# A change to a kernel

A Trainium2 kernel in raw Bass. Each change is traced through the code before it is run; then its result is given, and at the end why.

## The inputs

From the reference program:

~~~python
kernel_name = 'mk_prb_d1_jaxref_r8_c1e1c4'
~~~

The reference program's inputs, by name, type and shape:

~~~text
L0_attn_x: float32 [4, 512, 128]
L0_attn_Wq: float32 [128, 128]
L0_attn_Wk: float32 [128, 128]
L0_attn_Wv: float32 [128, 128]
L0_attn_Wo: float32 [128, 128]
L0_attn_W_down_kv: float32 [128, 32]
L0_attn_W_up_k: float32 [32, 128]
L0_attn_W_up_v: float32 [32, 128]
L0_ffn_Wr: float32 [8, 128]
L0_ffn_br: float32 [8]
L0_ffn_W1: float32 [8, 512, 128]
L0_ffn_b1: float32 [8, 512]
L0_ffn_W2: float32 [8, 128, 512]
L0_ffn_b2: float32 [8, 128]
L0_ffn_ln_w: float32 [128]
L0_ffn_ln_b: float32 [128]
~~~

## The kernel

This version passes the check below. Parts that the changes do not touch are left out, as marked.

~~~python
import concourse.bass as bass
# ... lines 2 to 7 stand in the diff
P = 128
B, S, D = 4, 512, 128
HEADS, HD = 16, 8
LATENT = 32
EXPERTS, F = 8, 512
QT = S // P
TILES = B * QT
PAIRS = B * HEADS
FC = F // P
# ... lines 17 to 33 stand in the diff
        wlatT_sb = sb("wlatT_sb", [LATENT, D])
        wrec_sb = sb("wrec_sb", [D, 2, D])
        wr_sb = sb("wr_sb", [EXPERTS, D])
        wrT_sb = sb("wrT_sb", [D, EXPERTS])
        rows_sb = sb("rows_sb", [1, EXPERTS + 2 * D])
        rows_bc = sb("rows_bc", [P, EXPERTS + 2 * D])
        ones_row = sb("ones_row", [1, P])
# ... lines 41 to 51 stand in the diff
        std = sb("std", [P, TILES])
        rstd = sb("rstd", [P, TILES])
        newton = sb("newton", [P, 3, TILES])
        logits = sb("logits", [P, TILES, EXPERTS])
        rank = sb("rank", [P, TILES, EXPERTS])
        first = sb("first", [P, TILES, EXPERTS])
        second = sb("second", [P, TILES, EXPERTS])
# ... lines 59 to 83 stand in the diff
        x_in = [sem(f"x_in{b}") for b in range(B)]
# ... lines 85 to 91 stand in the diff
        xnT_psum, xnT_ready = sem("xnT_psum"), sem("xnT_ready")
        wT_psum, wT_ready = sem("wT_psum"), sem("wT_ready")
        proj_psum, qk_ready, v_ready, logits_ready = (
            sem(n) for n in ("proj_psum", "qk_ready", "v_ready", "logits_ready"))
        gap_ready, gap_exp = sem("gap_ready"), sem("gap_exp")
        scores_ready, scores_read, max_ready, probs_ready = (
            sem(n) for n in ("scores_ready", "scores_read", "max_ready", "probs_ready"))
        probsT_psum, probsT_ready, attn_psum, attn_read = (
# ... lines 100 to 114 stand in the diff
                sp.dma_start(x_sb[:, b * QT:(b + 1) * QT, :],
                             x[b].rearrange("(t p) d -> p t d", p=P)).then_inc(x_in[b], 16)
            for dst, src in ((ident[:], identity), (wk_sb[:], wk), (wv_sb[:], wv), (wq_sb[:], wq),
                             (wdown_sb[:], w_down), (wup_sb[:, 0, :], w_up_k), (wup_sb[:, 1, :], w_up_v),
                             (wr_sb[:], w_router), (wo_sb[:], wo),
# ... lines 120 to 154 stand in the diff
            nc.tensor.matmul(ps[:, 1, 0:EXPERTS + 2 * D], ones_row[:], rows_sb[:], start=True, stop=True).then_inc(prep_psum, 1)
            pe.wait_ge(kv_sum, 1)
            nc.tensor.transpose(ps[:, 2, 0:D], wk_sb[:], ident[:]).then_inc(prep_psum, 1)
# ... lines 158 to 164 stand in the diff
                pe.wait_ge(xn_ready, (b + 1) * QT)
# ... lines 166 to 171 stand in the diff
                if b:
# ... lines 173 to 179 stand in the diff
                    nc.tensor.matmul(ps[:, 6, t * D:(t + 1) * D], tile, wrec_sb[:, 1, :], start=True, stop=True)
                for t in range(QT):
# ... lines 182 to 190 stand in the diff
                    last = nc.tensor.transpose(ps[:, g % 4, c * P:(c + 1) * P],
                                               src[:, (g % EXPERTS) * FC + c, :], ident[:])
                last.then_inc(wT_psum, 1)
# ... lines 194 to 230 stand in the diff
            last.then_inc(cwT_psum, 1)
            pe.wait_ge(cwT_ready, 1)
            for g in range(4):
                for t in range(4):
                    last = nc.tensor.matmul(ps[:, g, t * D:(t + 1) * D], cwT[:, g * 4 + t, :], b2_sb[:], start=True, stop=True)
            last.then_inc(bias_psum, 1)
            pe.wait_ge(acc_ready, 1)
            with pe.Fori(0, B) as b:
                for e in range(EXPERTS):
                    for c in range(FC):
                        pe.wait_ge(hidden_ready, b * (EXPERTS * FC) + max(e - 1, 0) * FC + (c + 1 if e else 0))
                        nc.tensor.matmul(ps[:, c, :], w1T[:, e * FC + c, :], xnT[:, bass.ds(b * S, S)],
                                         start=True, stop=True).then_inc(hidden_psum, 1)
                    pe.wait_ge(hidden_ready, b * (EXPERTS * FC) + (e + 1) * FC)
                    pe.wait_ge(y_read, b * EXPERTS + max(e - 1, 0))
                    for c in range(FC):
                        for t in range(QT):
                            last = nc.tensor.matmul(ps[:, 4 + e % 2, t * D:(t + 1) * D],
                                                    hidden[:, e % 2, c, t * P:(t + 1) * P], w2T[:, e * FC + c, :],
                                                    start=(c == 0 and t == 0), stop=(c == FC - 1 and t == QT - 1),
                                                    skip_group_check=True)
                    last.then_inc(y_psum, 1)
# ... lines 253 to 259 stand in the diff
                pe.wait_ge(attnT_ready, b + 1)
                for t in range(QT):
                    last = nc.tensor.matmul(ps[:, 4 + b, t * D:(t + 1) * D], attnT[:, b * QT + t, :], wo_sb[:],
                                            start=True, stop=True)
                last.then_inc(wo_psum, 1)
        @block.scalar
        def _(act):
            act.wait_ge(var_ready, 1)
            nc.scalar.activation(std[:], newton[:, 0, :], ACT.Sqrt).then_inc(std_ready, 1)
            for b in range(B):
                act.wait_ge(xnT_psum, b + 1)
                nc.scalar.copy(xnT[:, b * S:(b + 1) * S], ps[:, b, :]).then_inc(xnT_ready, 1)
# ... lines 272 to 279 stand in the diff
                nc.scalar.copy(dst[:, (g % EXPERTS) * FC:(g % EXPERTS + 1) * FC, :],
# ... lines 281 to 295 stand in the diff
                    for c in range(FC):
                        act.wait_ge(hidden_psum, b * (EXPERTS * FC) + (e * FC + c + 1))
                        nc.scalar.activation(hidden[:, e % 2, c, :], ps[:, c, :], ACT.Gelu,
                                             bias=b1T_sb[:, e * FC + c:e * FC + c + 1]).then_inc(hidden_ready, 1)
            for b in range(B):
                act.wait_ge(attnT_psum, b + 1)
                nc.scalar.copy(attnT[:, b * QT:(b + 1) * QT, :], ps[:, b, :].rearrange("p (t f) -> p t f", t=QT)).then_inc(attnT_ready, 1)
            act.wait_ge(z_var, 1)
            nc.scalar.activation(std[:], newton[:, 0, :], ACT.Sqrt).then_inc(z_std, 1)
# ... lines 305 to 314 stand in the diff
                v.wait_ge(done, 1)
                then(nc.vector.reciprocal(rstd[:], std[:]))
                then(nc.vector.tensor_tensor(newton[:, 2, :], rstd[:], rstd[:], ALU.mult))
                then(nc.vector.tensor_tensor(newton[:, 2, :], newton[:, 2, :], newton[:, 0, :], ALU.mult))
# ... lines 319 to 324 stand in the diff
            for b in range(B):
                v.wait_ge(x_in[b], 16)
                for t in range(b * QT, (b + 1) * QT):
                    last = nc.vector.bn_stats(stats[:, t, :], x_sb[:, t, :])
            then(last)
            for t in range(TILES):
                last = nc.vector.bn_aggr(mv[:, t, :], stats[:, t, :])
            then(last)
            refine_rstd(mv[:, :, 1], 1e-5, None, var_ready, std_ready)
# ... lines 334 to 341 stand in the diff
            v.wait_ge(prep_psum, 2)
            nc.vector.tensor_copy(rows_bc[:], ps[:, 1, 0:EXPERTS + 2 * D]).then_inc(prep_copied, 1)
            v.wait_ge(prep_psum, 3)
            nc.vector.tensor_copy(wkvT_sb[:], ps[:, 2, 0:D]).then_inc(prep_copied, 1)
# ... lines 346 to 359 stand in the diff
                then(nc.vector.tensor_reduce(largest, values, AX.X, ALU.max))
                then(nc.vector.tensor_tensor(pick[:], values, largest.unsqueeze(2).to_broadcast([P, TILES, EXPERTS]), ALU.is_equal))
                then(nc.vector.tensor_tensor(pick[:], pick[:], rank[:], ALU.mult))
# ... lines 363 to 367 left out
            nc.vector.tensor_tensor(top[:, 4, :], top[:, 1, :], top[:, 0, :], ALU.subtract).then_inc(gap_ready, 1)
            v.wait_ge(gap_exp, 1)
            then(nc.vector.tensor_scalar(top[:, 6, :], top[:, 5, :], 1.0, None, ALU.add))
            then(nc.vector.reciprocal(top[:, 6, :], top[:, 6, :]))
            then(nc.vector.tensor_tensor(top[:, 7, :], top[:, 5, :], top[:, 6, :], ALU.mult))
# ... lines 373 to 403 stand in the diff
            v.wait_ge(acc_ready, 1)
            with v.Fori(0, B) as b:
                for e in range(EXPERTS):
                    v.wait_ge(y_psum, b * EXPERTS + (e + 1))
                    v.wait_ge(y_read, b * EXPERTS + e)
                    for t in range(QT):
                        tile = acc[:, bass.ds(b * QT + t, 1), :]
                        last = nc.vector.scalar_tensor_tensor(
                            tile, ps[:, 4 + e % 2, t * D:(t + 1) * D], cw[:, bass.ds(b * QT + t, 1), e], tile,
                            ALU.mult, ALU.add)
                    last.then_inc(y_read, 1)
            v.wait_ge(y_read, B * EXPERTS)
            for t in range(TILES):
                last = nc.vector.bn_stats(stats[:, t, :], acc[:, t, :])
            then(last)
            for t in range(TILES):
                last = nc.vector.bn_aggr(mv[:, t, :], stats[:, t, :])
            then(last)
            refine_rstd(mv[:, :, 1], 1e-12, None, z_var, z_std)
            for t in range(TILES):
                last = nc.vector.tensor_scalar(z[:, t, :], acc[:, t, :], mv[:, t, 0:1], rstd[:, t:t + 1],
                                               ALU.subtract, ALU.mult)
            then(last)
# ... lines 427 to 433 stand in the diff
                                        ALU.add).then_inc(out_ready, 1)
NAMES = ["L0_attn_x", "L0_attn_Wq", "L0_attn_Wk", "L0_attn_Wv", "L0_attn_Wo", "L0_attn_W_down_kv",
         "L0_attn_W_up_k", "L0_attn_W_up_v", "L0_ffn_Wr", "L0_ffn_br", "L0_ffn_W1", "L0_ffn_b1",
         "L0_ffn_W2", "L0_ffn_b2", "L0_ffn_ln_w", "L0_ffn_ln_b"]
def kernel(**inputs):
# ... lines 439 to 441 left out
    nc = bacc.Bacc("TRN2", target_bir_lowering=False, num_devices=1)
# ... lines 443 to 449 stand in the diff
    result = run_bass_kernel_spmd(nc, [arrays], core_ids=[0])
    return result.results[0]["out"]
~~~

## The check

Each version is built for the chip and then run in the instruction-level simulator with its race detector on. The run must end, and the outputs must be finite and agree with the reference within bounds. A version can fail by a data race, a semaphore race, a deadlock, NaN or inf, wrong values, a read of memory that it has not written, or a refusal by the build. The simulator fills memory that was never written with NaN and refuses most reads of bytes that still belong to an earlier tile. The race detector takes semaphore waits and drains, with what follows from them, as order. Queue order serves between TensorE's matmuls and transposes, except in the row-tile case below; on another engine it does not order a compute instruction's write after an earlier compute instruction's read, whatever the distance. It also counts as data races, when nothing orders them, two engines on one PSUM bank and 32-partition quadrant, reads included; two matmuls from different row tiles of one tiling mode into one bank and quadrant; and two Pool instructions in which different Q7 cores both read or both write the same 16 partitions, the cores being counted from each operand's start partition. A wait on an engine's compute instruction covers its earlier compute instructions. Most reads of SBUF or PSUM bytes last written under another tensor's name are refused, padding included.

## Change 1, to the kernel above

~~~diff
--- before.py
+++ after.py
@@ -2,6 +2,8 @@
 from concourse import mybir
 from contextlib import ExitStack
 fp32 = mybir.dt.float32
+bf16 = mybir.dt.bfloat16
+i32 = mybir.dt.int32
 ALU = mybir.AluOpType
 ACT = mybir.ActivationFunctionType
 AX = mybir.AxisListType
@@ -17,17 +19,26 @@
 CLAMP = 10000.0
 SCALE = 1.0 / (float(D) ** 0.5 + 1e-8)
 SLOTS = 2
+SAFE = 64.0
+GROUP = 4
+GROUPS = PAIRS // GROUP
+UNITS = 2 * PAIRS
+QUADS = UNITS // GROUP
+PARTS = 3
+PRODUCTS = [(0, 0), (0, 1), (1, 0), (0, 2), (2, 0), (1, 1)]
+VW = HD + 1
 def build(nc, x, wq, wk, wv, wo, w_down, w_up_k, w_up_v, w_router, b_router, w1, b1, w2, b2, ln_w, ln_b,
-          decay, identity, out):
+          decay, identity, fold, mend, head_ones, out):
     with ExitStack() as ctx:
         def sb(name, shape, dt=fp32):
             return ctx.enter_context(nc.sbuf_tensor(name, shape, dt))
         def sem(name):
             return ctx.enter_context(nc.semaphore(name))
         x_sb = sb("x_sb", [P, TILES, D])
-        xn = sb("xn", [P, TILES, D])
+        xn = x_sb
         xnT = sb("xnT", [D, TILES * P])
         wq_sb, wk_sb, wv_sb, wo_sb = (sb(n, [D, D]) for n in ("wq_sb", "wk_sb", "wv_sb", "wo_sb"))
+        wq_cols = sb("wq_cols", [D, D])
         wdown_sb = sb("wdown_sb", [D, LATENT])
         wup_sb = sb("wup_sb", [LATENT, 2, D])
         wkvT_sb = sb("wkvT_sb", [D, D])
@@ -41,11 +52,11 @@
         b1_sb = sb("b1_sb", [EXPERTS * FC, P])
         b1T_sb = sb("b1T_sb", [P, EXPERTS * FC])
         b2_sb = sb("b2_sb", [EXPERTS, D])
-        w1_sb = sb("w1_sb", [P, EXPERTS * FC, D])
-        w2_sb = sb("w2_sb", [D, EXPERTS * FC, P])
+        w_raw = sb("w_raw", [P, 2, EXPERTS * FC, P])
+        w1_sb, w2_sb = w_raw[:, 0], w_raw[:, 1]
+        probs_fast = w_raw[:].rearrange("p a b c -> p (a b c)").rearrange("p (q g n) -> p q g n", q=2, g=GROUP)
         w1T = sb("w1T", [D, EXPERTS * FC, P])
         w2T = sb("w2T", [P, EXPERTS * FC, D])
-        decay_sb = sb("decay_sb", [P, QT, S])
         ident = sb("ident", [P, P])
         stats = sb("stats", [P, TILES, 6])
         mv = sb("mv", [P, TILES, 2])
@@ -59,25 +70,49 @@
         pick = sb("pick", [P, TILES, EXPERTS])
         top = sb("top", [P, 8, TILES])
         cw = sb("cw", [P, TILES, EXPERTS])
-        cwT = sb("cwT", [EXPERTS, TILES, P])
         qT_sb = sb("qT_sb", [D, TILES * P])
         kT_sb = sb("kT_sb", [D, TILES * P])
-        v_sb = sb("v_sb", [P, PAIRS, QT, HD])
-        attn = sb("attn", [P, QT, PAIRS, HD])
-        q_head = sb("q_head", [HD, SLOTS, S])
-        k_head = sb("k_head", [HD, SLOTS, S])
-        clipped = sb("clipped", [P, SLOTS, S])
-        decayed = sb("decayed", [P, SLOTS, S])
+        v_sb = sb("v_sb", [P, TILES, HEADS, VW])
+        attn = qT_sb[:].rearrange("p (t h d) -> p t h d", t=TILES, h=HEADS)
+        fold_sb = sb("fold_sb", [P, 2, S])
+        mend_sb = [sb(f"mend_sb{half}", [P, 2, (2 * half + 2) * P]) for half in range(2)]
+        ones_f = sb("ones_f", [P, HEADS])
+        ones_b = sb("ones_b", [P, HEADS], bf16)
+        squares = sb("squares", [P, 2, S], bf16)
+        square_sums = sb("square_sums", [P, 2 * B])
+        finite = sb("finite", [P, 2 * B])
+        all_finite = sb("all_finite", [P, 1])
+        norm_max = sb("norm_max", [HEADS, B, 2])
+        bound = sb("bound", [HEADS, B])
+        bound_max = sb("bound_max", [HEADS, 1])
+        verdict = sb("verdict", [1, 4])
+        flag = sb("flag", [1, 1], i32)
+        folded = sb("folded", [P, S])
+        parts = sb("parts", [P, 2, PARTS, S], bf16)
+        out_heads = sb("out_heads", [P, S])
+        inv_fast = sb("inv_fast", [P, QT, GROUP, 1])
+        stacked = sb("stacked", [P, 2, 2, HEADS, S], bf16)
+        q_rows, k_rows = stacked[:, 0], stacked[:, 1]
+        words = stacked[:].rearrange("p a b h s -> p (a b h s)").bitcast(fp32)
+        spot = [0]
+        def over(n, size, part=P):
+            a = words[0:part, spot[0]:spot[0] + n * size].rearrange("p (n s) -> p n s", n=n)
+            spot[0] += n * size
+            return a
+        decay_sb = over(QT, S)
+        q_head, k_head = over(SLOTS, S, HD), over(SLOTS, S, HD)
+        clipped, decayed, probs, probsT = (over(SLOTS, S) for _ in range(4))
+        spot[0] = 0
+        hidden = over(2 * FC, S).rearrange("p (a c) s -> p a c s", a=2)
+        cwT = over(TILES, P, EXPERTS)
+        x_again = over(TILES, D)
+        z = over(TILES, D)
         row_max = sb("row_max", [P, SLOTS])
         neg_max = sb("neg_max", [P, SLOTS])
-        probs = sb("probs", [P, SLOTS, S])
         row_sum = sb("row_sum", [P, SLOTS])
         inv_sum = sb("inv_sum", [P, SLOTS])
-        probsT = sb("probsT", [P, SLOTS, S])
-        hidden = sb("hidden", [P, 2, FC, S])
-        acc = sb("acc", [P, TILES, D])
-        attnT = sb("attnT", [D, TILES, P])
-        z = qT_sb[:].rearrange("p (t d) -> p t d", t=TILES)
+        acc = xn
+        attnT = kT_sb[:].rearrange("p (t f) -> p t f", t=TILES)
         ps = ctx.enter_context(nc.psum_tensor("ps", [P, 8, 512], fp32))
         q_scr = nc.dram_tensor("q_scr", (PAIRS, HD, S), fp32, kind="Internal").ap()
         k_scr = nc.dram_tensor("k_scr", (PAIRS, HD, S), fp32, kind="Internal").ap()
@@ -85,7 +120,7 @@
         small_in, w1_in, w2_in, decay_in = sem("small_in"), sem("w1_in"), sem("w2_in"), sem("decay_in")
         scratch_out, stored = sem("scratch_out"), sem("stored")
         head_in = [sem(f"head_in{u}") for u in range(SLOTS)]
-        dve = sem("dve_step")
+        dve, gen_step = sem("dve_step"), sem("gen_step")
         ones_set, kv_sum, var_ready, std_ready, xn_ready = (
             sem(n) for n in ("ones_set", "kv_sum", "var_ready", "std_ready", "xn_ready"))
         prep_psum, prep_copied = sem("prep_psum"), sem("prep_copied")
@@ -100,15 +135,61 @@
             sem(n) for n in ("probsT_psum", "probsT_ready", "attn_psum", "attn_read"))
         cw_ready, cwT_psum, cwT_ready, bias_psum, acc_ready = (
             sem(n) for n in ("cw_ready", "cwT_psum", "cwT_ready", "bias_psum", "acc_ready"))
+        x_back = sem("x_back")
+        const_in, zeroed, v_ones = sem("const_in"), sem("zeroed"), sem("v_ones")
+        squares_ready, norms_psum, norms_read, checks_ready, checks_psum, flag_ready = (
+            sem(n) for n in ("squares_ready", "norms_psum", "norms_read", "checks_ready", "checks_psum", "flag_ready"))
+        parts_ready = sem("parts_ready")
+        rows_in = [sem(f"rows_in{u}") for u in range(2)]
+        pool_step = sem("pool_step")
+        fast_scores, fast_fixed, fast_probs, fast_used, fast_out, fast_heads, fast_outT, fast_done = (
+            sem(n) for n in ("fast_scores", "fast_fixed", "fast_probs", "fast_used", "fast_out", "fast_heads",
+                             "fast_outT", "fast_done"))
+        fast_step, after_step = sem("fast_step"), sem("after_step")
         hidden_psum, hidden_ready, y_psum, y_read = (
             sem(n) for n in ("hidden_psum", "hidden_ready", "y_psum", "y_read"))
         attnT_psum, attnT_ready, wo_psum, z_var, z_std, out_ready = (
             sem(n) for n in ("attnT_psum", "attnT_ready", "wo_psum", "z_var", "z_std", "out_ready"))
-        SMALL = 15
         w_groups = 2 * EXPERTS
         def head_rows(ap, b):
             return ap[:, b * S:(b + 1) * S]
+        def split(eng, waiter, then, b, sides):
+            waiter.wait_ge(const_in, 48)
+            for side in sides:
+                kept = (qT_sb, kT_sb)[side]
+                buf = folded[:]
+                waiter.wait_ge(qk_ready, 2 * b + side + 1)
+                if b:
+                    waiter.wait_ge(rows_in[(b - 1) % 2], len(PRODUCTS) * 2 * 16 * ((b - 1) // 2 + 1))
+                then(eng.tensor_tensor(buf, kept[:, b * S:(b + 1) * S], fold_sb[:, side, :], ALU.mult))
+                then(eng.tensor_copy(parts[:, side, 0, :], buf), parts_ready)
+                then(eng.tensor_tensor(buf, buf, parts[:, side, 0, :], ALU.subtract))
+                then(eng.tensor_copy(parts[:, side, 1, :], buf), parts_ready)
+                then(eng.tensor_tensor(parts[:, side, 2, :], buf, parts[:, side, 1, :],
+                                       ALU.subtract), parts_ready)
         block = ctx.enter_context(nc.Block())
+        @block.gpsimd
+        def _(pool):
+            steps = [0]
+            def then(ins, signal=None):
+                if signal is None:
+                    steps[0] += 1
+                    ins.then_inc(pool_step, 1)
+                    pool.wait_ge(pool_step, steps[0])
+                else:
+                    ins.then_inc(signal, 1)
+                    done[0] += 1
+                    pool.wait_ge(signal, done[0])
+            done = [2 * PARTS]
+            nc.gpsimd.memset(stacked[:], 0.0).then_inc(zeroed, 1)
+            nc.gpsimd.memset(v_sb[:, :, :, HD:VW], 1.0).then_inc(v_ones, 1)
+            pool.wait_ge(parts_ready, 2 * PARTS)
+            split(nc.gpsimd, pool, then, 1, (0, 1))
+            pool.wait_ge(flag_ready, 1)
+            fast = pool.value_load(flag[0:1, 0:1], min_val=0, max_val=1)
+            with pool.If(fast == 1):
+                for b in range(2, B):
+                    split(nc.gpsimd, pool, then, b, (0, 1))
         @block.sync
         def _(sp):
             for b in range(B):
@@ -120,35 +201,61 @@
                              (b1_sb[:], b1.rearrange("e (c p) -> (e c) p", p=P)), (b2_sb[:], b2),
                              (rows_sb[0:1, 0:EXPERTS], b_router.rearrange("(a n) -> a n", a=1)),
                              (rows_sb[0:1, EXPERTS:EXPERTS + D], ln_w.rearrange("(a n) -> a n", a=1)),
-                             (rows_sb[0:1, EXPERTS + D:], ln_b.rearrange("(a n) -> a n", a=1))):
+                             (rows_sb[0:1, EXPERTS + D:], ln_b.rearrange("(a n) -> a n", a=1)), (ones_f[:], head_ones)):
                 sp.dma_start(dst, src).then_inc(small_in, 16)
-            sp.dma_start(decay_sb[:], decay.rearrange("(t p) k -> p t k", p=P)).then_inc(decay_in, 16)
-            sp.dma_start(w1_sb[:], w1.rearrange("e (c p) h -> p (e c) h", p=P)).then_inc(w1_in, 16)
-            sp.dma_start(w2_sb[:].rearrange("p (e c) f -> p e (c f)", c=FC),
+            sp.dma_start(fold_sb[:], fold).then_inc(const_in, 16)
+            for half in range(2):
+                sp.dma_start(mend_sb[half][:], mend[2 * half * P:(2 * half + 2) * P, 0:(2 * half + 2) * P]
+                             .rearrange("(t p) q -> p t q", p=P)).then_inc(const_in, 16)
+            sp.dma_start(w1_sb, w1.rearrange("e (c p) h -> p (e c) h", p=P)).then_inc(w1_in, 16)
+            sp.dma_start(w2_sb.rearrange("p (e c) f -> p e (c f)", c=FC),
                          w2.rearrange("e h f -> h e f")).then_inc(w2_in, 16)
-            sp.wait_ge(qk_ready, 2 * B)
-            for sc, src in ((q_scr, qT_sb), (k_scr, kT_sb)):
-                for b in range(B):
-                    sp.dma_start(sc[b * HEADS:(b + 1) * HEADS].rearrange("h d s -> (h d) s"),
-                                 head_rows(src, b)).then_inc(scratch_out, 16)
-            sp.wait_ge(scratch_out, 2 * B * 16)
-            def load_head(pair, u):
-                sp.dma_start(q_head[:, u:u + 1, :], q_scr[bass.ds(pair, 1)].rearrange("a d s -> d a s")).then_inc(head_in[u], 16)
-                sp.dma_start(k_head[:, u:u + 1, :], k_scr[bass.ds(pair, 1)].rearrange("a d s -> d a s")).then_inc(head_in[u], 16)
-            for u in range(SLOTS):
-                load_head(u, u)
-            with sp.Fori(0, PAIRS // SLOTS - 1) as m:
-                n = m * SLOTS
+            sp.wait_ge(zeroed, 1)
+            def stack_rows(b):
+                for side in range(2):
+                    for part in range(PARTS):
+                        sp.wait_ge(parts_ready, (b * 2 + side) * PARTS + part + 1)
+                        for n, product in enumerate(PRODUCTS):
+                            if product[side] == part:
+                                sp.dma_start(stacked[n * HD:(n + 1) * HD, side, b % 2, :, :],
+                                             parts[:, side, part, :]).then_inc(rows_in[b % 2], 16)
+            stack_rows(0)
+            stack_rows(1)
+            sp.wait_ge(flag_ready, 1)
+            fast = sp.value_load(flag[0:1, 0:1], min_val=0, max_val=1)
+            for b in range(2):
+                sp.wait_ge(rows_in[b], len(PRODUCTS) * 2 * 16)
+            with sp.If(fast == 1):
+                for b in range(2, B):
+                    sp.wait_ge(fast_scores, (b - 1) * UNITS // B)
+                    stack_rows(b)
+            with sp.Else():
+                sp.dma_start(decay_sb, decay.rearrange("(t p) k -> p t k", p=P)).then_inc(decay_in, 16)
+                for sc, src in ((q_scr, qT_sb), (k_scr, kT_sb)):
+                    for b in range(B):
+                        sp.dma_start(sc[b * HEADS:(b + 1) * HEADS].rearrange("h d s -> d h s"),
+                                     head_rows(src, b)).then_inc(scratch_out, 16)
+                sp.wait_ge(scratch_out, 2 * B * 16)
+                def load_head(pair, u):
+                    sp.dma_start(q_head[:, u:u + 1, :], q_scr[bass.ds(pair, 1)].rearrange("a d s -> d a s")).then_inc(head_in[u], 16)
+                    sp.dma_start(k_head[:, u:u + 1, :], k_scr[bass.ds(pair, 1)].rearrange("a d s -> d a s")).then_inc(head_in[u], 16)
                 for u in range(SLOTS):
-                    sp.wait_ge(scores_ready, (n + (u + 1)) * QT)
-                    load_head(n + (SLOTS + u), u)
+                    load_head(u, u)
+                with sp.Fori(0, PAIRS // SLOTS - 1) as m:
+                    n = m * SLOTS
+                    for u in range(SLOTS):
+                        sp.wait_ge(scores_ready, (n + (u + 1)) * QT)
+                        load_head(n + (SLOTS + u), u)
+            sp.wait_ge(cwT_psum, 1)
+            for b in range(B):
+                sp.dma_start(x_again[:, b * QT:(b + 1) * QT, :], x[b].rearrange("(t p) d -> p t d", p=P)).then_inc(x_back, 16)
             for t in range(TILES):
                 sp.wait_ge(out_ready, t + 1)
                 sp.dma_start(out[t // QT, (t % QT) * P:(t % QT + 1) * P, :], z[:, t, :]).then_inc(stored, 16)
             sp.wait_ge(stored, TILES * 16)
         @block.tensor
         def _(pe):
-            pe.wait_ge(small_in, 14 * 16)
+            pe.wait_ge(small_in, 15 * 16)
             pe.wait_ge(ones_set, 1)
             nc.tensor.transpose(ps[:, 0, 0:EXPERTS], wr_sb[:], ident[0:EXPERTS, 0:EXPERTS])
             nc.tensor.transpose(ps[:, 0, 8:40], b1_sb[:], ident[0:32, 0:32]).then_inc(prep_psum, 1)
@@ -158,7 +265,7 @@
             pe.wait_ge(prep_copied, 3)
             nc.tensor.matmul(ps[0:LATENT, 3, 0:D], wdown_sb[:], wkvT_sb[:], start=True, stop=True).then_inc(prep_psum, 1)
             pe.wait_ge(prep_copied, 4)
-            nc.tensor.matmul(ps[:, 4, 0:2 * D], wlatT_sb[:], wup_sb[:].rearrange("l a d -> l (a d)"),
+            nc.tensor.matmul(ps[:, 5, 0:2 * D], wlatT_sb[:], wup_sb[:].rearrange("l a d -> l (a d)"),
                              start=True, stop=True).then_inc(prep_psum, 1)
             pe.wait_ge(prep_copied, 5)
             for b in range(B):
@@ -166,6 +273,13 @@
                 for t in range(QT):
                     last = nc.tensor.transpose(ps[:, b, t * P:(t + 1) * P], xn[:, b * QT + t, :], ident[:])
                 last.then_inc(xnT_psum, 1)
+            def norms(b):
+                pe.wait_ge(squares_ready, 2 * (b + 1))
+                if b:
+                    pe.wait_ge(norms_read, b)
+                for side in range(2):
+                    last = nc.tensor.matmul(ps[0:HEADS, side, :], ones_b[:], squares[:, side, :], start=True, stop=True)
+                last.then_inc(norms_psum, 1)
             for b in range(B):
                 tok = slice(b * S, (b + 1) * S)
                 pe.wait_ge(xnT_ready, b + 1)
@@ -173,7 +287,7 @@
                     pe.wait_ge(qk_ready, 2 * b)
                     pe.wait_ge(v_ready, b)
                     pe.wait_ge(logits_ready, b)
-                nc.tensor.matmul(ps[:, 4, :], wq_sb[:], xnT[:, tok], start=True, stop=True)
+                nc.tensor.matmul(ps[:, 4, :], wq_cols[:], xnT[:, tok], start=True, stop=True)
                 nc.tensor.matmul(ps[:, 5, :], wrec_sb[:, 0, :], xnT[:, tok], start=True, stop=True)
                 for t in range(QT):
                     tile = xnT[:, (b * QT + t) * P:(b * QT + t + 1) * P]
@@ -182,9 +296,18 @@
                     tile = xnT[:, (b * QT + t) * P:(b * QT + t + 1) * P]
                     last = nc.tensor.matmul(ps[:, 7, t * EXPERTS:(t + 1) * EXPERTS], tile, wrT_sb[:], start=True, stop=True)
                 last.then_inc(proj_psum, 1)
+                if b:
+                    norms(b - 1)
+            norms(B - 1)
+            pe.wait_ge(checks_ready, 1)
+            nc.tensor.transpose(ps[0:1, 2, 0:P], all_finite[:], ident[:])
+            nc.tensor.transpose(ps[0:1, 2, P:P + HEADS], bound_max[:], ident[0:HEADS, 0:HEADS]).then_inc(checks_psum, 1)
             for g in range(w_groups):
                 src, loaded = (w1_sb, w1_in) if g < EXPERTS else (w2_sb, w2_in)
                 pe.wait_ge(loaded, 16)
+                if g == 0:
+                    pe.wait_ge(norms_read, B)
+                    pe.wait_ge(flag_ready, 1)
                 if g >= 4:
                     pe.wait_ge(wT_ready, g - 3)
                 for c in range(FC):
@@ -194,37 +317,86 @@
             pe.wait_ge(wT_ready, w_groups)
             pe.wait_ge(qk_ready, 2 * B)
             pe.wait_ge(v_ready, B)
-            def scores(pair, u, t):
-                s = t % SLOTS
-                nc.tensor.matmul(ps[:, s, :], q_head[:, u, t * P:(t + 1) * P], k_head[:, u, :],
-                                 start=True, stop=True).then_inc(scores_ready, 1)
-            def transposes(s):
-                for k in range(QT):
-                    last = nc.tensor.transpose(ps[:, 2 + s, k * P:(k + 1) * P], probs[:, s, k * P:(k + 1) * P], ident[:])
-                last.then_inc(probsT_psum, 1)
-            def outputs(pair, s):
-                for k in range(QT):
-                    last = nc.tensor.matmul(ps[:, 4 + s, 0:HD], probsT[:, s, k * P:(k + 1) * P],
-                                            v_sb[:, bass.ds(pair, 1), k, :], start=(k == 0), stop=(k == QT - 1))
-                last.then_inc(attn_psum, 1)
-            with pe.Fori(0, PAIRS // SLOTS) as m:
-                n = m * SLOTS
-                for u in range(SLOTS):
-                    pe.wait_ge(head_in[u], (n * 16 + 32))
+            fast = pe.value_load(flag[0:1, 0:1], min_val=0, max_val=1)
+            with pe.If(fast == 1):
+                def scores(n):
+                    group, half, g = n // (2 * GROUP), n // GROUP % 2, n % GROUP
+                    b, h = divmod(group * GROUP + g, HEADS)
+                    if n % (UNITS // B) == 0:
+                        pe.wait_ge(rows_in[b % 2], (b // 2 + 1) * len(PRODUCTS) * 2 * 16)
+                    if n >= 2:
+                        pe.wait_ge(fast_probs, n - 1)
+                    for k in range(2):
+                        keys = (2 * half + k) * P
+                        last = nc.tensor.matmul(ps[:, 2 * (n % 2) + k, :], k_rows[:, b % 2, h, keys:keys + P],
+                                                q_rows[:, b % 2, h, :], start=True, stop=True)
+                    last.then_inc(fast_scores, 1)
+                def outputs(quad, k):
+                    group, half = divmod(quad, 2)
+                    tile = 2 * half + k
+                    if k == 0:
+                        pe.wait_ge(fast_probs, (quad + 1) * GROUP)
+                    if tile == 0 and group:
+                        pe.wait_ge(fast_heads, group)
+                    for g in range(GROUP):
+                        b, h = divmod(group * GROUP + g, HEADS)
+                        last = nc.tensor.matmul(ps[32 * g:32 * g + VW, 4, :], v_sb[:, b * QT + tile, h, :],
+                                                probs_fast[:, quad % 2, g, k * S:(k + 1) * S],
+                                                start=(tile == 0), stop=(tile == QT - 1))
+                    if k == 1:
+                        last.then_inc(fast_used, 1)
+                def turn(group):
+                    pe.wait_ge(fast_heads, group + 1)
+                    if group:
+                        pe.wait_ge(fast_done, group)
                     for t in range(QT):
-                        s = t % SLOTS
-                        step = (n + u) * QT + t
-                        if u or t >= SLOTS:
-                            pe.wait_ge(scores_read, step - 1)
-                        else:
-                            pe.wait_ge(scores_read, (n + u) * QT + (t - t % SLOTS))
-                        scores(n + u, u, t)
-                        pe.wait_ge(probs_ready, step + 1)
-                        transposes(s)
-                        pe.wait_ge(probsT_ready, step + 1)
-                        outputs(n + u, s)
+                        last = nc.tensor.transpose(ps[:, 5, t * P:(t + 1) * P], out_heads[:, t * P:(t + 1) * P], ident[:])
+                    last.then_inc(fast_outT, 1)
+                pe.wait_ge(v_ones, 1)
+                scores(0)
+                scores(1)
+                for n in range(2, UNITS + 4):
+                    if n < UNITS:
+                        scores(n)
+                    quad, at = divmod(n - 1 - GROUP, GROUP)
+                    if 0 <= quad < QUADS and at < 2:
+                        outputs(quad, at)
+                    if quad >= 1 and quad % 2 == 0 and at == 2:
+                        turn(quad // 2 - 1)
+                turn(GROUPS - 1)
+                pe.wait_ge(fast_done, GROUPS)
+            with pe.Else():
+                def scores(pair, u, t):
+                    s = t % SLOTS
+                    nc.tensor.matmul(ps[:, s, :], q_head[:, u, t * P:(t + 1) * P], k_head[:, u, :],
+                                     start=True, stop=True).then_inc(scores_ready, 1)
+                def transposes(s):
+                    for k in range(QT):
+                        last = nc.tensor.transpose(ps[:, 2 + s, k * P:(k + 1) * P], probs[:, s, k * P:(k + 1) * P], ident[:])
+                    last.then_inc(probsT_psum, 1)
+                def outputs(b, h, s):
+                    for k in range(QT):
+                        last = nc.tensor.matmul(ps[:, 4 + s, 0:HD], probsT[:, s, k * P:(k + 1) * P],
+                                                v_sb[:, bass.ds(b * QT + k, 1), bass.ds(h, 1), 0:HD], start=(k == 0), stop=(k == QT - 1))
+                    last.then_inc(attn_psum, 1)
+                with pe.Fori(0, B) as b, pe.Fori(0, HEADS // SLOTS) as m:
+                    n = b * HEADS + m * SLOTS
+                    for u in range(SLOTS):
+                        pe.wait_ge(head_in[u], (n * 16 + 32))
+                        for t in range(QT):
+                            s = t % SLOTS
+                            step = (n + u) * QT + t
+                            if u or t >= SLOTS:
+                                pe.wait_ge(scores_read, step - 1)
+                            else:
+                                pe.wait_ge(scores_read, (n + u) * QT + (t - t % SLOTS))
+                            scores(n + u, u, t)
+                            pe.wait_ge(probs_ready, step + 1)
+                            transposes(s)
+                            pe.wait_ge(probsT_ready, step + 1)
+                            outputs(b, m * SLOTS + u, s)
+                pe.wait_ge(attn_read, PAIRS * QT)
             pe.wait_ge(cw_ready, 1)
-            pe.wait_ge(attn_read, PAIRS * QT)
             for g in range(4):
                 for t in range(4):
                     last = nc.tensor.transpose(ps[0:EXPERTS, g, t * P:(t + 1) * P], cw[:, g * 4 + t, :], ident[:])
@@ -253,7 +425,7 @@
             for b in range(B):
                 for t in range(QT):
                     last = nc.tensor.transpose(ps[:, b, t * P:(t + 1) * P],
-                                               attn[:, t, b * HEADS:(b + 1) * HEADS, :].rearrange("p h d -> p (h d)"), ident[:])
+                                               attn[:, b * QT + t, :, :].rearrange("p h d -> p (h d)"), ident[:])
                 last.then_inc(attnT_psum, 1)
             pe.wait_ge(y_read, B * EXPERTS)
             for b in range(B):
@@ -272,8 +444,12 @@
             for b in range(B):
                 tok = slice(b * S, (b + 1) * S)
                 act.wait_ge(proj_psum, b + 1)
-                nc.scalar.mul(qT_sb[:, tok], ps[:, 4, :], SCALE).then_inc(qk_ready, 1)
-                nc.scalar.copy(kT_sb[:, tok], ps[:, 5, :]).then_inc(qk_ready, 1)
+                if b:
+                    act.wait_ge(norms_psum, b)
+                for side, (kept, scale) in enumerate(((qT_sb, SCALE), (kT_sb, 1.0))):
+                    nc.scalar.activation(squares[:, side, :], ps[:, 4 + side, :], ACT.Square, scale=scale,
+                                         accum_out=square_sums[:, 2 * b + side:2 * b + side + 1]).then_inc(squares_ready, 1)
+                    nc.scalar.mul(kept[:, tok], ps[:, 4 + side, :], scale).then_inc(qk_ready, 1)
             for g in range(0, w_groups):
                 dst = w1T if g < EXPERTS else w2T
                 act.wait_ge(wT_psum, g + 1)
@@ -281,15 +457,26 @@
                                ps[:, g % 4, :].rearrange("p (c f) -> p c f", c=FC)).then_inc(wT_ready, 1)
             act.wait_ge(gap_ready, 1)
             nc.scalar.activation(top[:, 5, :], top[:, 4, :], ACT.Exp).then_inc(gap_exp, 1)
-            with act.Fori(0, PAIRS) as n:
-                for t in range(QT):
-                    s = t % SLOTS
-                    step = n * QT + t
-                    act.wait_ge(max_ready, step + 1)
-                    nc.scalar.activation(probs[:, s, :], decayed[:, s, :], ACT.Exp, bias=neg_max[:, s:s + 1],
-                                         accum_out=row_sum[:, s:s + 1]).then_inc(probs_ready, 1)
-                    act.wait_ge(probsT_psum, step + 1)
-                    nc.scalar.copy(probsT[:, s, :], ps[:, 2 + s, :]).then_inc(probsT_ready, 1)
+            act.wait_ge(flag_ready, 1)
+            fast = act.value_load(flag[0:1, 0:1], min_val=0, max_val=1)
+            with act.If(fast == 1):
+                for n in range(UNITS):
+                    quad, g = divmod(n, GROUP)
+                    act.wait_ge(fast_fixed, n + 1)
+                    if quad >= 2 and g == 0:
+                        act.wait_ge(fast_used, quad - 1)
+                    nc.scalar.activation(probs_fast[:, quad % 2, g, :].rearrange("p (k q) -> p k q", k=2),
+                                         ps[:, 2 * (n % 2):2 * (n % 2) + 2, :], ACT.Exp).then_inc(fast_probs, 1)
+            with act.Else():
+                with act.Fori(0, PAIRS) as n:
+                    for t in range(QT):
+                        s = t % SLOTS
+                        step = n * QT + t
+                        act.wait_ge(max_ready, step + 1)
+                        nc.scalar.activation(probs[:, s, :], decayed[:, s, :], ACT.Exp, bias=neg_max[:, s:s + 1],
+                                             accum_out=row_sum[:, s:s + 1]).then_inc(probs_ready, 1)
+                        act.wait_ge(probsT_psum, step + 1)
+                        nc.scalar.copy(probsT[:, s, :], ps[:, 2 + s, :]).then_inc(probsT_ready, 1)
             with act.Fori(0, B) as b:
                 for e in range(EXPERTS):
                     act.wait_ge(y_psum, b * EXPERTS + max(e - 1, 0))
@@ -305,10 +492,16 @@
         @block.vector
         def _(v):
             steps = [0]
-            def then(ins, n=1):
-                steps[0] += 1
-                ins.then_inc(dve, 1)
-                v.wait_ge(dve, steps[0])
+            split_done = [0]
+            def then(ins, signal=None):
+                if signal is None:
+                    steps[0] += 1
+                    ins.then_inc(dve, 1)
+                    v.wait_ge(dve, steps[0])
+                else:
+                    ins.then_inc(signal, 1)
+                    split_done[0] += 1
+                    v.wait_ge(signal, split_done[0])
             def refine_rstd(var, eps, waits, signal, done):
                 then(nc.vector.tensor_scalar(newton[:, 0, :], var, eps, None, ALU.add))
                 nc.vector.tensor_copy(newton[:, 1, :], newton[:, 0, :]).then_inc(signal, 1)
@@ -319,6 +512,7 @@
                 then(nc.vector.tensor_scalar(newton[:, 2, :], newton[:, 2, :], -0.5, 1.5, ALU.mult, ALU.add))
                 then(nc.vector.tensor_tensor(rstd[:], rstd[:], newton[:, 2, :], ALU.mult))
             nc.vector.memset(ones_row[:], 1.0).then_inc(ones_set, 1)
+            then(nc.vector.memset(ps[:, 4, :], 0.0))
             for e in range(EXPERTS):
                 last = nc.vector.memset(rank[:, :, e:e + 1], float(EXPERTS - e))
             then(last)
@@ -334,8 +528,11 @@
             for t in range(TILES):
                 nc.vector.tensor_scalar(xn[:, t, :], x_sb[:, t, :], mv[:, t, 0:1], rstd[:, t:t + 1],
                                         ALU.subtract, ALU.mult).then_inc(xn_ready, 1)
-            v.wait_ge(small_in, 14 * 16)
+            v.wait_ge(small_in, 15 * 16)
             nc.vector.tensor_tensor(wk_sb[:], wk_sb[:], wv_sb[:], ALU.add).then_inc(kv_sum, 1)
+            then(nc.vector.tensor_copy(wq_cols[:].rearrange("p (d h) -> p d h", h=HEADS),
+                                       wq_sb[:].rearrange("p (h d) -> p d h", d=HD)))
+            then(nc.vector.tensor_copy(ones_b[:], ones_f[:]))
             v.wait_ge(prep_psum, 1)
             nc.vector.tensor_copy(wrT_sb[:], ps[:, 0, 0:EXPERTS])
             nc.vector.tensor_copy(b1T_sb[:], ps[:, 0, 8:40]).then_inc(prep_copied, 1)
@@ -346,14 +543,37 @@
             v.wait_ge(prep_psum, 4)
             nc.vector.tensor_copy(wlatT_sb[:], ps[0:LATENT, 3, 0:D]).then_inc(prep_copied, 1)
             v.wait_ge(prep_psum, 5)
-            nc.vector.tensor_copy(wrec_sb[:], ps[:, 4, 0:2 * D].rearrange("p (a d) -> p a d", a=2)).then_inc(prep_copied, 1)
+            then(nc.vector.tensor_copy(wrec_sb[:, 0, :].rearrange("p (d h) -> p d h", h=HEADS),
+                                       ps[:, 5, 0:D].rearrange("p (h d) -> p d h", d=HD)))
+            nc.vector.tensor_copy(wrec_sb[:, 1, :], ps[:, 5, D:2 * D]).then_inc(prep_copied, 1)
+            def norm_maxima(b):
+                v.wait_ge(norms_psum, b + 1)
+                nc.vector.tensor_reduce(norm_max[:, b, :], ps[0:HEADS, 0:2, :], AX.X, ALU.max).then_inc(norms_read, 1)
+            def check_range():
+                v.wait_ge(squares_ready, 2 * B)
+                then(nc.vector.tensor_scalar(finite[:], square_sums[:], 1e30, None, ALU.is_le))
+                v.wait_ge(norms_read, B)
+                then(nc.vector.tensor_reduce(all_finite[:], finite[:], AX.X, ALU.min))
+                then(nc.vector.tensor_tensor(bound[:], norm_max[:, :, 0], norm_max[:, :, 1], ALU.mult))
+                nc.vector.tensor_reduce(bound_max[:], bound[:], AX.X, ALU.max).then_inc(checks_ready, 1)
+                v.wait_ge(checks_psum, 1)
+                then(nc.vector.tensor_reduce(verdict[:, 0:1], ps[0:1, 2, 0:P], AX.X, ALU.min))
+                then(nc.vector.tensor_reduce(verdict[:, 1:2], ps[0:1, 2, P:P + HEADS], AX.X, ALU.max))
+                then(nc.vector.tensor_scalar(verdict[:, 2:3], verdict[:, 1:2], SAFE * SAFE, None, ALU.is_le))
+                nc.vector.tensor_tensor(flag[:], verdict[:, 2:3], verdict[:, 0:1], ALU.mult).then_inc(flag_ready, 1)
             for b in range(B):
                 v.wait_ge(proj_psum, b + 1)
-                nc.vector.tensor_copy(v_sb[:, b * HEADS:(b + 1) * HEADS, :, :],
-                                      ps[:, 6, :].rearrange("p (k h d) -> p h k d", k=QT, h=HEADS)).then_inc(v_ready, 1)
+                nc.vector.tensor_copy(v_sb[:, b * QT:(b + 1) * QT, :, 0:HD],
+                                      ps[:, 6, :].rearrange("p (k h d) -> p k h d", k=QT, h=HEADS)).then_inc(v_ready, 1)
                 nc.vector.tensor_tensor(logits[:, b * QT:(b + 1) * QT, :],
                                         ps[:, 7, 0:QT * EXPERTS].rearrange("p (t e) -> p t e", t=QT),
                                         rows_bc[:, None, 0:EXPERTS].to_broadcast([P, QT, EXPERTS]), ALU.add).then_inc(logits_ready, 1)
+                if b:
+                    norm_maxima(b - 1)
+                if b == 0:
+                    split(nc.vector, v, then, 0, (0, 1))
+            norm_maxima(B - 1)
+            check_range()
             v.wait_ge(logits_ready, B)
             def top_one(values, largest, onehot):
                 ranks = top[:, 2, :]
@@ -373,31 +593,64 @@
             then(nc.vector.tensor_tensor(first[:], first[:], top[:, 6, :].unsqueeze(2).to_broadcast([P, TILES, EXPERTS]), ALU.mult))
             then(nc.vector.tensor_tensor(second[:], second[:], top[:, 7, :].unsqueeze(2).to_broadcast([P, TILES, EXPERTS]), ALU.mult))
             nc.vector.tensor_tensor(cw[:], first[:], second[:], ALU.add).then_inc(cw_ready, 1)
-            v.wait_ge(decay_in, 16)
-            base = steps[0]
-            LOOP = 3
-            with v.Fori(0, PAIRS) as n:
-                for t in range(QT):
-                    s = t % SLOTS
-                    step = n * QT + t
-                    v.wait_ge(scores_ready, step + 1)
-                    nc.vector.tensor_scalar(clipped[:, s, :], ps[:, s, :], CLAMP, -CLAMP, ALU.min, ALU.max).then_inc(scores_read, 1)
-                    v.wait_ge(scores_read, step + 1)
-                    v.wait_ge(probs_ready, n * QT + max(t - 1, 0))
-                    nc.vector.tensor_tensor(decayed[:, s, :], clipped[:, s, :], decay_sb[:, t, :], ALU.mult).then_inc(dve, 1)
-                    v.wait_ge(dve, step * LOOP + (base + 1))
-                    nc.vector.tensor_reduce(row_max[:, s:s + 1], decayed[:, s, :], AX.X, ALU.max).then_inc(dve, 1)
-                    v.wait_ge(dve, step * LOOP + (base + 2))
-                    nc.vector.tensor_scalar(neg_max[:, s:s + 1], row_max[:, s:s + 1], -1.0, None, ALU.mult).then_inc(max_ready, 1)
-                    v.wait_ge(probs_ready, step + 1)
-                    nc.vector.reciprocal(inv_sum[:, s:s + 1], row_sum[:, s:s + 1]).then_inc(dve, 1)
-                    v.wait_ge(dve, step * LOOP + (base + 3))
-                    v.wait_ge(attn_psum, step + 1)
-                    nc.vector.tensor_scalar(attn[:, t, bass.ds(n, 1), :], ps[:, 4 + s, 0:HD].unsqueeze(1), inv_sum[:, s:s + 1], None,
-                                            ALU.mult).then_inc(attn_read, 1)
-            steps[0] = base + LOOP * PAIRS * QT
+            v.wait_ge(flag_ready, 1)
+            fast = v.value_load(flag[0:1, 0:1], min_val=0, max_val=1)
+            with v.If(fast == 1):
+                v.wait_ge(const_in, 48)
+                def heads(group):
+                    v.wait_ge(fast_used, 2 * (group + 1))
+                    if group:
+                        v.wait_ge(fast_outT, group)
+                    nc.vector.tensor_copy(out_heads[:], ps[:, 4, :]).then_inc(fast_heads, 1)
+                def normalise(group):
+                    b, h = divmod(group * GROUP, HEADS)
+                    v.wait_ge(fast_outT, group + 1)
+                    if group:
+                        v.wait_ge(fast_done, group)
+                    turned = ps[:, 5, :].rearrange("p (t g w) -> p t g w", t=QT, g=GROUP)
+                    nc.vector.reciprocal(inv_fast[:], turned[:, :, :, HD:VW]).then_inc(fast_step, 1)
+                    v.wait_ge(fast_step, group + 1)
+                    nc.vector.tensor_tensor(attn[:, b * QT:(b + 1) * QT, h:h + GROUP, :], turned[:, :, :, 0:HD],
+                                            inv_fast[:].to_broadcast([P, QT, GROUP, HD]), ALU.mult).then_inc(fast_done, 1)
+                for n in range(UNITS + 2 * GROUP):
+                    if n < UNITS:
+                        half = n // GROUP % 2
+                        wide = (2 * half + 2) * P
+                        scores = ps[:, 2 * (n % 2):2 * (n % 2) + 2, 0:wide]
+                        v.wait_ge(fast_scores, n + 1)
+                        nc.vector.tensor_tensor(scores, scores, mend_sb[half][:],
+                                                ALU.mult).then_inc(fast_fixed, 1)
+                    group, at = divmod(n - 2 * GROUP, 2 * GROUP)
+                    if group >= 0 and at == 3:
+                        heads(group)
+                    if group >= 0 and at == 6:
+                        normalise(group)
+            with v.Else():
+                v.wait_ge(decay_in, 16)
+                base = 0
+                LOOP = 3
+                with v.Fori(0, B) as b, v.Fori(0, HEADS) as h:
+                    n = b * HEADS + h
+                    for t in range(QT):
+                        s = t % SLOTS
+                        step = n * QT + t
+                        v.wait_ge(scores_ready, step + 1)
+                        nc.vector.tensor_scalar(clipped[:, s, :], ps[:, s, :], CLAMP, -CLAMP, ALU.min, ALU.max).then_inc(scores_read, 1)
+                        v.wait_ge(scores_read, step + 1)
+                        v.wait_ge(probs_ready, n * QT + max(t - 1, 0))
+                        nc.vector.tensor_tensor(decayed[:, s, :], clipped[:, s, :], decay_sb[:, t, :], ALU.mult).then_inc(gen_step, 1)
+                        v.wait_ge(gen_step, step * LOOP + (base + 1))
+                        nc.vector.tensor_reduce(row_max[:, s:s + 1], decayed[:, s, :], AX.X, ALU.max).then_inc(gen_step, 1)
+                        v.wait_ge(gen_step, step * LOOP + (base + 2))
+                        nc.vector.tensor_scalar(neg_max[:, s:s + 1], row_max[:, s:s + 1], -1.0, None, ALU.mult).then_inc(max_ready, 1)
+                        v.wait_ge(probs_ready, step + 1)
+                        nc.vector.reciprocal(inv_sum[:, s:s + 1], row_sum[:, s:s + 1]).then_inc(gen_step, 1)
+                        v.wait_ge(gen_step, step * LOOP + (base + 3))
+                        v.wait_ge(attn_psum, step + 1)
+                        nc.vector.tensor_scalar(attn[:, bass.ds(b * QT + t, 1), bass.ds(h, 1), :], ps[:, 4 + s, 0:HD].unsqueeze(1).unsqueeze(1), inv_sum[:, s:s + 1], None,
+                                                ALU.mult).then_inc(attn_read, 1)
             v.wait_ge(cwT_psum, 1)
-            then(nc.vector.tensor_copy(cwT[:].rearrange("e t p -> e (t p)"), ps[0:EXPERTS, 0:4, :].rearrange("e g p -> e (g p)")))
+            then(nc.vector.tensor_copy(cwT.rearrange("e t p -> e (t p)"), ps[0:EXPERTS, 0:4, :].rearrange("e g p -> e (g p)")))
             nc.vector.tensor_copy(top[:, 3, :], top[:, 2, :]).then_inc(cwT_ready, 1)
             v.wait_ge(bias_psum, 1)
             nc.vector.tensor_tensor(acc[:], ps[:, 0:4, :].rearrange("p g (t d) -> p (g t) d", t=4), xn[:], ALU.add).then_inc(acc_ready, 1)
@@ -427,7 +680,8 @@
             wide = lambda a: rows_bc[:, None, EXPERTS + a * D:EXPERTS + (a + 1) * D].to_broadcast([P, TILES, D])
             then(nc.vector.tensor_tensor(z, z, wide(0), ALU.mult))
             then(nc.vector.tensor_tensor(z, z, wide(1), ALU.add))
-            then(nc.vector.tensor_tensor(z, z, x_sb[:], ALU.add))
+            v.wait_ge(x_back, B * 16)
+            then(nc.vector.tensor_tensor(z, z, x_again, ALU.add))
             v.wait_ge(wo_psum, B)
             for t in range(TILES):
                 nc.vector.tensor_tensor(z[:, t, :], ps[:, 4 + t // QT, (t % QT) * D:(t % QT + 1) * D], z[:, t, :],
@@ -443,7 +697,14 @@
     arrays = {name: np.ascontiguousarray(inputs[name]) for name in NAMES}
     at = np.arange(S, dtype=np.float32)
     arrays["decay"] = np.exp(np.float32(-0.01 * 0.01) * np.abs(at[:, None] - at[None, :])).astype(np.float32)
+    rate = 0.01 * 0.01
+    place = np.arange(S, dtype=np.float64)
+    arrays["fold"] = np.ascontiguousarray(np.broadcast_to(
+        np.stack([np.exp(-rate * place), np.exp(rate * place)]).astype(np.float32), (P, 2, S)))
+    arrays["mend"] = np.exp(-2 * rate * np.maximum(place[:, None] - place[None, :], 0)).astype(np.float32)
+    arrays["head_ones"] = np.tile(np.eye(HEADS, dtype=np.float32), (HD, 1))
     arrays["identity"] = np.eye(P, dtype=np.float32)
+    arrays = {n: arrays[n] for n in NAMES + ["decay", "identity", "fold", "mend", "head_ones"]}
     aps = [nc.dram_tensor(n, a.shape, mybir.dt.from_np(a.dtype), kind="ExternalInput").ap() for n, a in arrays.items()]
     out = nc.dram_tensor("out", (B, S, D), fp32, kind="ExternalOutput").ap()
     build(nc, *aps, out)
~~~

### Trace

1. The diff in order.
- Header: adds bf16/i32, UNITS=128, QUADS=32, GROUPS=16, PARTS=3, six PRODUCTS.
- Buffers: `xn = x_sb`, `acc = xn`; `attn` views qT_sb, `attnT` views kT_sb, `probs_fast` views w_raw; the general path's scratch, hidden, cwT, x_again and z view `stacked`.
- Semaphores: parts_ready, rows_in[2], flag_ready, fast_*, gen_step, x_back and others.
- Pool: memsets, splits b=1..3. Sync: constants, `stack_rows`, If/Else, x reload.
- Tensor: prep in bank 5, norms in banks 0/1, checks in bank 2, fast attention in banks 0-5.
- Scalar: Square with accumulation, fast Exp. Vector: wq_cols, checks, mend multiply, heads, normalise.
- Host: fold, mend, head_ones.

2. Space is near the limit. Up to b2_sb the tensors take 26464 bytes. w_raw adds 32768 and w1T/w2T 32768, giving 92000. From ident to cw comes to 96928, and qT/kT reach 113312. v_sb (9216) gives 122528, fold 126624, mend 132768, ones 132864, squares 134912, the small check tensors 135052, folded 137100, parts 143244, out_heads 145292, inv_fast 145356, stacked 210892, row statistics 210924. The same sum for the old version is 211136. Padding the eight small check tensors to 32 bytes adds 116. The total stays below the old one and below about 208 KiB.

3. Do the overlays stay inside `stacked`? It holds 16384 fp32 words. The general path uses 2048+2048+4096 = 8192. The later set uses 4096+2048+2048+2048 = 10240. Both fit under one tensor name.

4. Input counts: the small loads are 14 plus ones_f, and both waits say `15 * 16`. const_in gets fold plus two mends, 48. x_back gets four DMAs, 64. These agree.

5. Splits. Vector raises parts_ready to 6, waiting after each instruction. Pool starts after `pool.wait_ge(parts_ready, 2 * PARTS)` with `done = [2 * PARTS]`, so the increments are never mixed. Is parts[] overwritten under a DMA? Each side issues six DMAs, so one batch adds 12*16 = 192. Batch 1 waits rows_in[0] >= 192, batch 2 rows_in[1] >= 192, batch 3 rows_in[0] >= 384. The waits are full counts, as the Trainium skill's DMA page requires, and no later round can issue before them: round 2 needs parts made after the wait. `folded` passes from Vector to Pool under parts_ready 6.

6. wq_cols and `wrec_sb[:, 0, :]` use (d h) columns, so the source row is d*16+h. The destination slice [8,16,512] walks the same order as [128,512]. Each side keeps a legal partition dim of its own. The two shapes differ in rank with equal element counts; the Trainium skill does not say whether the builder takes this. It remains a small doubt. Products give partitions 0..47; the rest are zero from the memset, ordered by `sp.wait_ge(zeroed, 1)`.

7. Reuse of stacked: batch 2 waits fast_scores >= 32, which is batch 0's 32 units; batch 3 waits 64. Tensor's unit 64 waits rows_in[0] >= 384. Closed.

8. Norms. norms(0) writes banks 0/1 after squares_ready 2, which Scalar reaches only after all its xnT copies, so the banks are free. Scalar at b=1 waits proj_psum 2, then norms_psum 1; Tensor issues norms(0) right after proj(1), so no cycle. norms(1) waits norms_read 1, which Vector gives in its b=1 trip. head_ones row d*16+h selects h. The checks use bank 2, and weight transposes wait flag_ready, after the verdict reads.

9. Fast loop, first trips. scores(0), scores(1) fill banks 0-1 and 2-3. Vector multiplies, fast_fixed n+1; Scalar exponentiates, fast_probs n+1. scores(2) waits fast_probs 1, which frees banks 0-1 for both engines, since Scalar had waited on fast_fixed. n=5: outputs(0,0) waits fast_probs 4. n=10: outputs(1,1) makes fast_used 2.

10. Can Vector and Tensor block each other? Vector's n=11 runs heads(0), needing fast_used 2, given at Tensor n=10. Tensor n=13 waits fast_heads 1, already reachable. Vector n=14 runs normalise(0), waiting fast_outT 1. Tensor n=15 needs fast_probs 14, units 0..13, all fixed, then turn(0). It proceeds. Middle: heads(1) at n=19 needs fast_used 4, from Tensor n=18. End: heads(15) at 131 needs fast_used 32, from Tensor n=130; turn(15) follows, normalise(15) at 134.

11. probs_fast: unit 8 waits fast_used 1, unit 12 fast_used 2, so each half is read before rewriting. Its first write follows wT_psum 16, when w_raw has been read.

12. Bank 4: four outputs at partitions 0, 32, 64, 96 with 9 rows. The PSUM page gives zero regions per bank and quadrant, so the four open groups do not clear each other. `tensor_copy(out_heads[:], ps[:, 4, :])` also reads rows never given by outputs; these hold the q projection, finite, and land in unused transpose columns. out_heads is rewritten after fast_outT, inv_fast after fast_done.

13. Values: fold gives exp(-r(i-j)); mend multiplies exp(-2r(j-i)) where key exceeds query. For half 0 queries above 255 need factor 1, so width 256 suffices. The product of the squared norms <= 64*64 bounds scores by 64, so Exp without a maximum stays finite and clipping is idle. Three bf16 parts with six products keep near-fp32 precision.

14. Aliases. normalise writes batch b's columns of qT after that batch's split was loaded through rows_in. attnT writes kT later still. xn in place follows the waited bn_stats. cwT, x_again and z follow the end of attention through cwT_psum; in Else, clipped and decayed were read under gen_step and probs_ready. Else starts decay's DMA after rows_in[0] and rows_in[1] reach 192, so the stack copies have landed. Vector's n waits gen_step from base 0 with three increments per step, which matches. `d h s` in the scratch store matches the new row order.

15. No fault follows. The riskiest access is the shared `parts`/`stacked` rotation between Pool, DMA and Tensor, closed by the rows_in waits at 192 and 384 and `sp.wait_ge(fast_scores, (b - 1) * UNITS // B)`. Residual doubt is the builder's view of unequal DMA ranks. The forecast is a pass.

Verdict before the run: it passes the check (chance of passing: 83 in 100).

### Result

The version passed the check.

## Why change 1 passed

A near version failed with a data race:

~~~text
RaceCondition: Single-core race (core 0)
READ(v_sb) without proper synchronization with prior op WRITE(v_sb) which is Pool instruction #6, but this READ is only synchronized with Pool instructions through #5.
Prior Instruction I-53 :  PL Memset out=[dt.float32@v_sb_set+8:[[2304, 128], [9, 256]]] mode=Const constant=1065353216  update:S[v_ones]++1
Current Instruction I-576 :  PE Matmult wait:S[fast_probs]>=4 out=[dt.float32@ps_set+2048:[[4096, 9], [1, 512]]] in=[dt.float32@w_raw_set:[[8192, 128], [1, 512]], dt.float32@v_sb_set:[[2304, 128], [1, 9]]] start_tensor_calc=True stop_tensor_calc=False tile_size=(128, 32) tile_position=(0, 0) 
~~~

From that version to this one:

~~~diff
--- before.py
+++ after.py
@@ -353,4 +353,5 @@
                         last = nc.tensor.transpose(ps[:, 5, t * P:(t + 1) * P], out_heads[:, t * P:(t + 1) * P], ident[:])
                     last.then_inc(fast_outT, 1)
+                pe.wait_ge(v_ones, 1)
                 scores(0)
                 scores(1)
@@ -605,4 +606,6 @@
                     b, h = divmod(group * GROUP, HEADS)
                     v.wait_ge(fast_outT, group + 1)
+                    if group:
+                        v.wait_ge(fast_done, group)
                     turned = ps[:, 5, :].rearrange("p (t g w) -> p t g w", t=QT, g=GROUP)
                     nc.vector.reciprocal(inv_fast[:], turned[:, :, :, HD:VW]).then_inc(fast_step, 1)
@@ -623,6 +626,4 @@
                     if group >= 0 and at == 6:
                         normalise(group)
-                heads(GROUPS - 1)
-                normalise(GROUPS - 1)
             with v.Else():
                 v.wait_ge(decay_in, 16)
~~~

The new matmul reads all nine columns of `v_sb`. Vector fills `0:HD`, but the last column is 1.0 from Pool's `nc.gpsimd.memset(v_sb[:, :, :, HD:VW], 1.0).then_inc(v_ones, 1)`. In the fast branch `pe.wait_ge(v_ones, 1)` stands before `scores(0)`, hence before every `outputs`.

The near version lacks that line. Its message names the Pool memset I-53, which is Pool instruction #6, and the matmul I-576, waiting only on `fast_probs` 4. It says the read is synchronized with Pool through #5. Likely #5 is the `stacked` memset: Sync waits `zeroed` before `stack_rows(0)`, and Tensor waits on those DMAs through `rows_in[0]`. Batch 0's `parts` come from Vector, so nothing there covers the later memset. Pool's own splits reach Tensor through `rows_in[1]`, first waited for at unit 32, far after the first `outputs`. The Else branch reads only `0:HD` and needs no such wait.

The deciding rule, from the check's description and the message: a wait on an engine's compute instruction covers that instruction and the engine's earlier compute instructions, not a later one. The memset is real work on another engine, so the missing order is real on a chip too; that was not run.

The trace in hindsight. The forecast was right. No step of the trace holds the deciding line, "v_ones" awaited before the ninth column is read; the last step ranked the `parts`/`stacked` rotation as the riskiest access. Recounted: 210924 bytes plus 116 of padding for the small check tensors and 72 between the row statistics is 211112, below the old 211136, which counts no padding; one batch adds 192 to `rows_in`; heads(15) falls at 131, normalise(15) at 134. The pass settles step 6's doubt about the [128,512] to [8,16,512] DMA: the builder takes it. It does not settle the Else branch unless the test input took it. No step rested on a left-out line.

To carry over. When a matmul's operand is widened by a constant column that another engine sets, look for a wait on that setter's own semaphore before the first read; a wait that reaches an earlier instruction of the same engine does not cover it.
